# A change to a kernel

A Trainium2 kernel in raw Bass. Each change is traced through the code before it is run; then its result is given, and at the end why.

## The inputs

From the reference program:

~~~python
kernel_name = 'mk_decoder_postln_d1_seqx_r8_cbb2b7'
~~~

The reference program's inputs, by name, type and shape:

~~~text
x: float32 [32, 128, 128]
ctx_1024: float32 [32, 128, 128]
mask_Bx1xSxS2_bk1: bool [32, 1, 128, 128]
L0_attn_w_in: float32 [812, 128]
L0_attn_w_out: float32 [128, 256]
L0_attn_dt_bias: float32 [4]
L0_attn_D: float32 [4]
L0_xattn_Wq: float32 [128, 128]
L0_xattn_bq: float32 [128]
L0_xattn_Wk: float32 [128, 128]
L0_xattn_bk: float32 [128]
L0_xattn_Wv: float32 [128, 128]
L0_xattn_bv: float32 [128]
L0_xattn_Wo: float32 [128, 128]
L0_xattn_bo: float32 [128]
L0_ffn_gate_w: float32 [16, 128]
L0_ffn_gate_bias: float32 [16]
L0_ffn_Wg: float32 [16, 64, 128]
L0_ffn_Wu: float32 [16, 64, 128]
L0_ffn_Wd: float32 [16, 128, 64]
L0_ffn_Ws_g: float32 [128, 128]
L0_ffn_Ws_u: float32 [128, 128]
L0_ffn_Ws_d: float32 [128, 128]
~~~

## The kernel

This version passes the check below. Parts that the changes do not touch are left out, as marked.

~~~python
from contextlib import ExitStack
import concourse.bass as bass
from concourse import mybir
F32 = mybir.dt.float32
F32R = mybir.dt.float32r
BF16 = mybir.dt.bfloat16
U8 = mybir.dt.uint8
ALU = mybir.AluOpType
ACT = mybir.ActivationFunctionType
AX_X = mybir.AxisListType.X
P = 128
NSEQ = 32
GS = 4
NG = NSEQ // GS
GT = GS * P
D_INNER = 256
HEADS = 4
HD = D_INNER // HEADS
# ... lines 19 to 39 left out
class Sem:
    def __init__(self, ctx, nc, name, n=1, by=1):
        self.sem = ctx.enter_context(nc.semaphore(name))
        self.n, self.by = n, by
    def prime(self, eng):
        eng.sem_inc(self.sem, 2 * self.n * self.by)
    def at(self, g, k=0):
        return (g * self.n + (2 * self.n + k + 1)) * self.by
class DmaSem:
    def __init__(self, ctx, nc, name, dmas=1):
        self.sem = [ctx.enter_context(nc.semaphore(f"{name}{k}")) for k in range(2)]
        self.step = 16 * dmas
    def prime(self, eng):
        for s in self.sem:
            eng.sem_inc(s, self.step)
    def at(self, g, par):
        return g * (self.step // 2) + self.step * (4 - par) // 2
# ... lines 57 to 66 left out
    for left in range(3, -1, -1):
# ... lines 68 to 73 left out
def residual_sum(dve, g, bank, other, normed, done, res, times=1.0):
    dve.wait_ge(normed.sem, normed.at(g - 1, 3))
    dve.scalar_tensor_tensor(res[:, :, :], other, times, bank[:, :].rearrange("p (b d) -> p b d", b=GS), ALU.mult, ALU.add)\
        .then_inc(done.sem, 1)
def statistics(dve, g, done, passed, res, stats, mv):
# ... lines 79 to 82 left out
    dve.sem_inc(passed, 1)
    for b in range(GS):
        dve.bn_aggr(mv[:, b, :], stats[:, b, :]).then_inc(done.sem, 1)
def normalise_pool(pool, g, res_ready, done, res, mv, rstd, norm_c, out, out_free=None):
    pool.wait_ge(res_ready.sem, res_ready.at(g, 2 * GS))
    pool.tensor_tensor(rstd[:, :], mv[:, :, 1], norm_c[:, 0, :], ALU.add).then_inc(done.sem, 1)
# ... lines 89 to 94 left out
    pool.tensor_tensor(out, res[:, :, :], bc(rstd[:, :, None], [P, GS, P]), ALU.mult).then_inc(done.sem, 1)
# ... lines 96 to 99 left out
def projection_tensors(ctx, nc, t):
    def sb(name, shape, dt=F32):
        return ctx.enter_context(nc.sbuf_tensor(name, shape, dt))
    def sem(name, n=1):
        return Sem(ctx, nc, name, n)
# ... lines 105 to 107 left out
    a.cin = sb("cin", [P, 2, GT])
    a.c_hl, a.xT_hl = sb("c_hl", [P, 2, GT], F32R), sb("xT_hl", [P, 2, GT], F32R)
    a.part = sb("q_part", [P, 3, GT], BF16), sb("k_part", [P, 3, GT], BF16)
    a.rest = sb("rest", [P, 2, GT])
    a.dram = [nc.dram_tensor(n, (2, rows, P, GT), BF16, kind="Internal").ap() for n, rows in (("q_scratch", NP), ("k_scratch", 3))]
    a.first = sb("q_stack0", [P, XH // 2, GT], BF16), sb("k_stack0", [P, XH // 2, GT], BF16)
    a.ones = ctx.enter_context(nc.semaphore("k_stack0_ones"))
    a.mask8 = sb("mask8", [P, 2, KINDS * GT], U8)
    a.d_mask = DmaSem(ctx, nc, "mask_in")
    a.d_c, a.a_c, a.v_c = DmaSem(ctx, nc, "ctx_in"), sem("ctx_hi"), sem("ctx_lo")
    a.p_x, a.a_x, a.v_x = sem("x1T_mm"), sem("x1T_hi"), sem("x1T_lo")
    a.mm = sem("q_mm"), sem("k_mm")
    a.act, a.dve, a.third = (sem("q_act", 2), sem("k_act", 2)), (sem("q_rest"), sem("k_rest")), (sem("q_third"), sem("k_third"))
    a.stored = DmaSem(ctx, nc, "q_stored", 3), DmaSem(ctx, nc, "k_stored", 1)
    a.stacked = [[DmaSem(ctx, nc, f"{x}_stacked{h}_", n) for h in range(2)] for x, n in (("q", 2), ("k", 6))]
    return a
def context_hi(act, a, g, par):
    act.wait_ge(a.d_c.sem[par], a.d_c.at(g, par))
    act.wait_ge(a.mm[1].sem, a.mm[1].at(g - 1))
    act.activation(a.c_hl[:, 0, :], a.cin[:, par, :], ACT.Copy).then_inc(a.a_c.sem, 1)
def x1T_hi(act, a, g, bank):
    act.wait_ge(a.p_x.sem, a.p_x.at(g))
    act.wait_ge(a.mm[0].sem, a.mm[0].at(g - 1))
    act.activation(a.xT_hl[:, 0, :], bank[:, :], ACT.Copy).then_inc(a.a_x.sem, 1)
def context_lo(dve, a, g, par):
    dve.wait_ge(a.a_c.sem, a.a_c.at(g))
    dve.tensor_tensor(a.c_hl[:, 1, :], a.cin[:, par, :], a.c_hl[:, 0, :].bitcast(F32), ALU.subtract).then_inc(a.v_c.sem, 1)
def x1T_lo(dve, a, g, bank):
    dve.wait_ge(a.a_x.sem, a.a_x.at(g))
    dve.tensor_tensor(a.xT_hl[:, 1, :], bank[:, :], a.xT_hl[:, 0, :].bitcast(F32), ALU.subtract).then_inc(a.v_x.sem, 1)
def part_first(act, a, g, par, which, bank):
    act.wait_ge(a.mm[which].sem, a.mm[which].at(g))
    act.wait_ge(a.stored[which].sem[1 - par], a.stored[which].at(g - 1, 1 - par))
    act.activation(a.part[which][:, 0, :], bank[:, :], ACT.Identity, bias=a.bqk[:, which:which + 1]).then_inc(a.act[which].sem, 1)
def part_second(act, a, g, which):
    act.wait_ge(a.dve[which].sem, a.dve[which].at(g))
    act.activation(a.part[which][:, 1, :], a.rest[:, which, :], ACT.Copy).then_inc(a.act[which].sem, 1)
def part_rest(dve, a, g, which, bank):
    dve.wait_ge(a.third[which].sem, a.third[which].at(g - 1))
    dve.wait_ge(a.act[which].sem, a.act[which].at(g, 0))
    dve.scalar_tensor_tensor(a.rest[:, which, :], bank[:, :], a.bqk[:, which:which + 1], a.part[which][:, 0, :],
                             ALU.add, ALU.subtract).then_inc(a.dve[which].sem, 1)
# ... lines 150 to 155 left out
        mm = pe.transpose(bank[:, b * P:(b + 1) * P], src[:, b, :], t["ident32"][:, :])
# ... lines 157 to 161 left out
        mm = pe.matmul(bank[:, :], a.wqk_hl[:, which, w, :], src[:, v, :], start=(n == 0), stop=(n == 2))
    mm.then_inc(a.mm[which].sem, 1)
def store_parts(sp, a, g, par, which):
    sp.wait_ge(a.third[which].sem, a.third[which].at(g))
    for done in a.stacked[which]:
        sp.wait_ge(done.sem[par], done.at(g - 2, par))
    if which:
        sp.dma_start(a.dram[1][par].rearrange("r p t -> p r t"), a.part[1][:, :, :]).then_inc(a.stored[1].sem[par], 16)
        return
    for r, n, p in PAIRS:
        sp.dma_start(a.dram[0][par, r:r + n].rearrange("r p t -> p r t"), bc(a.part[0][:, p, None, :], [P, n, GT]))\
            .then_inc(a.stored[0].sem[par], 16)
def stack_k(sp, a, par, half, k_stack):
    tok = slice(half * 2 * P, half * 2 * P + 2 * P)
    rows = a.dram[1][par].rearrange("r (e j c) t -> j r e c t", e=XD, j=2)
    for j in range(2):
        for r, n in ((0, 3), (3, 2), (5, 1)):
            sp.dma_start(k_stack[64 * j + r * XD:64 * j + (r + n) * XD, :, tok],
                         rows[j][0:n].rearrange("r e c t -> (r e) c t")[:, :, tok]).then_inc(a.stacked[1][half].sem[par], 16)
def stack_q(sp, a, par, half, q_stack):
    tok = slice(half * 2 * P, half * 2 * P + 2 * P)
    rows = a.dram[0][par].rearrange("r (e j c) t -> j (r e) c t", e=XD, j=2)
    for j in range(2):
        sp.dma_start(q_stack[64 * j:64 * j + NP * XD, :, tok], rows[j][:, :, tok]).then_inc(a.stacked[0][half].sem[par], 16)
# ... lines 186 to 193 left out
def mixer(nc, t, d, psum, a):
    with ExitStack() as ctx:
        def sb(name, shape, dt=F32):
            return ctx.enter_context(nc.sbuf_tensor(name, shape, dt))
        def sem(name, n=1, by=1):
            return Sem(ctx, nc, name, n, by)
# ... lines 200 to 202 left out
        w_z = sb("w_z", [P, 2, D_INNER], F32R)
        w_x = sb("w_x", [P, 2, D_INNER], F32R)
        w_dx = sb("w_dx", [P, 2, D_INNER], F32R)
        w_out = t["w_out"]
        upto = sb("upto", [P, P])
        after = sb("after", [P, P], F32R)
        acausal = sb("acausal", [P, P], BF16)
        phase = sb("phase", [P, 1])
        soft = sb("soft", [P, NSEQ, 2 * HEADS])
        gate = sb("gate", [P, NSEQ, HEADS])
        ngate = sb("ngate", [P, NSEQ, HEADS])
        gamma = sb("gamma", [P, NSEQ, HEADS])
        beta = sb("beta", [P, NSEQ, HEADS])
        decay = sb("decay", [P, NSEQ, HEADS])
        alpha = sb("alpha", [P, NSEQ, HEADS])
        dec_hl = sb("dec_hl", [P, 2, NSEQ, HEADS])
        dec_r = sb("dec_r", [P, NSEQ, HEADS], F32R)
        half_dt = sb("half_dt", [P, NSEQ, HEADS])
        th = sb("th", [P, NSEQ, ROT])
        w_loaded, const = sem("w_loaded", 1, 16), sem("const")
# ... lines 223 to 230 stand in the diff
        s_whole, s_frac, s_trig = sem("whole_ready", 2), sem("frac_ready", 2), sem("trig_ready", 2)
        s_feat = sem("feat_mm", 6)
        s_hiz = sem("feat_act", 4)
# ... lines 234 to 240 stand in the diff
        s_mix = sem("mix_ready", GS)
        s_y = sem("y_mm", GS)
        s_yg, s_o, s_x = t["y_gated"], t["out_mm"], t["x_in"]
        c_rot = sb("c_rot", [P, 2, 2, 2, GT])
        s_zero = ctx.enter_context(nc.semaphore("x_zero_columns"))
        s_off = ctx.enter_context(nc.semaphore("c_rot_zeroed"))
        act_passed = ctx.enter_context(nc.semaphore("mixer_act_passed"))
        dve_passed = ctx.enter_context(nc.semaphore("mixer_dve_passed"))
        P0, P1, PX, PD, PG, PY0, PY1, PO = psum
        HALVES = (slice(0, NSEQ // 2), slice(NSEQ // 2, NSEQ))
        def angles(act, g):
            for k in range(2):
                act.wait_ge(s_theta.sem, s_theta.at(g, k))
                act.wait_ge(s_frac.sem, s_frac.at(g - 1, k))
                act.activation(ang[:, k, :], (P0, P1)[k][:, :], ACT.Identity, bias=phase[:, 0:1]).then_inc(s_ang.sem, 1)
        def sines(act, g):
            for k in range(2):
                act.wait_ge(s_frac.sem, s_frac.at(g, k))
                act.wait_ge(s_prod.sem, s_prod.at(g - 1, 3))
                act.activation(trig[:, k, :], frac[:, k, :], ACT.Sin, scale=TWO_PI).then_inc(s_trig.sem, 1)
        def split_hi(act, g, par):
            act.wait_ge(s_y.sem, s_y.at(g - 2, 3))
            act.sem_inc(act_passed, 1)
            act.activation(xhl[:, par, 0, :, 1:], xT[:, bass.ds(g * GS, GS), :], ACT.Copy).then_inc(s_hi.sem, 1)
        def steps_of(pool, g):
            pool.wait_ge(s_theta.sem, s_theta.at(g - 1, 1))
            for cs in range(2):
                pool.tensor_tensor(turns[:, :, :, cs, :],
                                   bc(th[:, bass.ds(g * GS, GS), None, :], [P, GS, HEADS, ROT]),
                                   bc(half_dt[:, bass.ds(g * GS, GS), :, None], [P, GS, HEADS, ROT]),
                                   ALU.mult).then_inc(s_turns.sem, 1)
# ... lines 272 to 277 stand in the diff
                dve.wait_ge(s_trig.sem, s_trig.at(g - 1, k))
                dve.tensor_tensor(frac[:, k, :], ang[:, k, :], whole[:, k, :], ALU.subtract).then_inc(s_frac.sem, 1)
        def split_lo(dve, g, par):
            dve.wait_ge(s_hi.sem, s_hi.at(g))
            dve.tensor_tensor(xhl[:, par, 1, :, 1:], xT[:, bass.ds(g * GS, GS), :], xhl[:, par, 0, :, 1:].bitcast(F32),
                              ALU.subtract)\
                .then_inc(s_lo.sem, 1)
        def theta(pe, g):
            pe.wait_ge(s_turns.sem, s_turns.at(g, 1))
            for k in range(2):
                pe.wait_ge(s_prod.sem, s_prod.at(g - 1, 6 + k))
                for b in range(GS):
                    mm = pe.matmul((P0, P1)[k][:, b * P:(b + 1) * P],
                                   turns[:, b, 2 * k:2 * k + 2, :, :].rearrange("p h c r -> p (h c r)"),
                                   upto[:, :], start=True, stop=True)
                mm.then_inc(s_theta.sem, 1)
        def features(pe, g, par, cs):
            pe.wait_ge(s_lo.sem, s_lo.at(g))
            freed = [(s_ang, 0), (s_ang, 1), (s_prod, 1), (s_prod, 3), (s_prod, 4), (s_prod, 5)]
            for c in cs:
# ... lines 298 to 301 left out
                for n, (i, v) in enumerate(((0, 0), (0, 1), (1, 0))):
                    mm = pe.matmul(bank[0:m, :], w[:, i, :], xhl[:, par, v, :, 1:], start=(n == 0), stop=(n == 2))
                mm.then_inc(s_feat.sem, 1)
        def coefficients(pool, half):
            seqs, n = HALVES[half], 7 * half
            dt, dec, hi, lo = soft[:, seqs, 0:4], decay[:, seqs, :], dec_hl[:, 0, seqs, :], dec_hl[:, 1, seqs, :]
            pool.tensor_tensor(dec, dec, dt, ALU.mult).then_inc(s_coef, 1)
            pool.wait_ge(s_coef, n + 1)
            pool.tensor_copy(dec_r[:, seqs, :], dec).then_inc(s_coef, 1)
            pool.tensor_tensor(gamma[:, seqs, :], gate[:, seqs, :], dt, ALU.mult).then_inc(s_coef, 1)
            pool.wait_ge(s_coef, n + 3)
            pool.tensor_copy(hi, dec_r[:, seqs, :].bitcast(F32)).then_inc(s_coef, 1)
            pool.tensor_tensor(ngate[:, seqs, :], dt, gamma[:, seqs, :], ALU.subtract).then_inc(s_coef, 1)
# ... lines 315 to 319 left out
        def betas(pool, half):
            seqs = HALVES[half]
            pool.wait_ge(s_alpha, half + 1)
            pool.tensor_tensor(beta[:, seqs, :], ngate[:, seqs, :], alpha[:, seqs, :], ALU.mult).then_inc(s_coef, 1)
        with ExitStack() as c1:
            w_in = c1.enter_context(nc.sbuf_tensor("w_in", [P, O_S + SMALL], F32))
            w_dx32 = c1.enter_context(nc.sbuf_tensor("w_dx32", [P, D_INNER], F32))
# ... lines 327 to 335 left out
            s_att = c1.enter_context(nc.semaphore("att_weights"))
            BIASED, DONE = (18, 36), (35, 53)
            s_xt = [c1.enter_context(nc.semaphore(f"xt_loaded{g}")) for g in range(NG)]
            s_mm = c1.enter_context(nc.semaphore("small_mm"))
            s_ev = c1.enter_context(nc.semaphore("small_copied"))
            s_act = c1.enter_context(nc.semaphore("small_act"))
            s_dve = c1.enter_context(nc.semaphore("small_dve"))
            s_pool = c1.enter_context(nc.semaphore("mixer_consts"))
            s_wl = c1.enter_context(nc.semaphore("mixer_weights"))
            s_win = c1.enter_context(nc.semaphore("w_in_loaded"))
            block = c1.enter_context(nc.Block())
            @block.sync
            def _(sp):
                sp.dma_start(w_in[:, :], d["w_inT"]).then_inc(s_win, 16)
                for g in range(NG):
                    sp.dma_start(xT[:, g * GS:(g + 1) * GS, :], d["xT"][:, g * GT:(g + 1) * GT]
# ... lines 352 to 357 left out
                sp.dma_start(a.cin[:, :, :], d["ctxT"][:, 0:2 * GT].rearrange("p (g t) -> p g t", t=GT)).then_inc(s_att, 16)
# ... lines 359 to 389 left out
            def _(pe):
                for s in (s_theta, s_feat, s_dec, s_xx, s_g, s_y, s_o):
# ... lines 392 to 407 left out
            def _(act):
# ... lines 409 to 412 left out
                for half, seqs in enumerate(HALVES):
                    for g in range(half * NG // 2, (half + 1) * NG // 2):
                        act.wait_ge(s_mm, g + 1)
                        act.activation(small[:, g * GS:(g + 1) * GS, :], psum[g % 2][:, 0:GS * SMALL], ACT.Copy).then_inc(s_ev, 1)
# ... lines 417 to 427 left out
            def _(dve):
# ... lines 429 to 433 left out
                for s in (s_lo, s_prod, s_w, s_mix, s_yg, s_whole, s_frac):
                    s.prime(dve)
                dve.memset(xhl[:, :, :, :, 0:1].bitcast(F32), 0.0).then_inc(s_zero, 1)
# ... lines 437 to 443 left out
                link(dve.tensor_tensor(w_dx32[:, :].rearrange("p (h e) -> p h e", h=HEADS),
                                       w_in[:, O_X:O_X + D_INNER].rearrange("p (h e) -> p h e", h=HEADS),
                                       bc(d_skip[:, :, None], [P, HEADS, HD]), ALU.mult))
# ... lines 447 to 449 left out
                parts += [(w_z[:, :, :], w_in[:, O_Z:O_Z + D_INNER]), (w_x[:, :, :], w_in[:, O_X:O_X + D_INNER]),
# ... lines 451 to 461 left out
                for half, seqs in enumerate(HALVES):
                    u, e, s, q, p = (x[:, seqs, :] for x in (soft, e8, s8, q8, p8))
                    dve.wait_ge(s_ev, (half + 1) * NG // 2)
                    link(dve.tensor_tensor(u, small[:, seqs, 0:8], bc(dt_bias[:, None, :], [P, NSEQ // 2, 8]), ALU.add))
                    assert steps[0] == BIASED[half], steps
                    dve.wait_ge(s_act, 4 * half + 2)
                    link(dve.tensor_scalar(gate[:, seqs, :], ngate[:, seqs, :], 1.0, None, ALU.add))
                    link(dve.reciprocal(gate[:, seqs, :], gate[:, seqs, :]))
                    dve.wait_ge(s_act, 4 * half + 4)
                    link(dve.tensor_scalar(s, e, 2.0, None, ALU.add))
                    link(dve.reciprocal(q, s))
                    link(dve.tensor_tensor(s, e, q, ALU.mult))
                    link(dve.tensor_tensor(p, s, s, ALU.mult))
                    link(dve.tensor_scalar(q, p, 1.0 / 13, None, ALU.mult))
                    for k in range(5, 0, -1):
                        link(dve.scalar_tensor_tensor(q, q, 1.0 / (2 * k + 1), p, ALU.add, ALU.mult))
                    link(dve.scalar_tensor_tensor(q, q, 1.0, s, ALU.add, ALU.mult))
                    link(dve.tensor_scalar(p, u, 0.0, None, ALU.max))
                    link(dve.scalar_tensor_tensor(u, q, 2.0, p, ALU.mult, ALU.add))
                    link(dve.tensor_scalar(half_dt[:, seqs, :], soft[:, seqs, 0:4], 0.5, None, ALU.mult))
                    link(dve.tensor_scalar(decay[:, seqs, :], soft[:, seqs, 4:8], -1.0, -A_FLOOR, ALU.mult, ALU.min))
                    assert steps[0] == DONE[half], steps
                fractions(dve, 0)
        xres = sb("xres0", [P, GS, P]), t["xres1"]
        b_rot = sb("b_rot", [P, 2, 2, GT])
        plain = sb("plain", [PLAIN, 2, 2, 2, GT], F32R)
        tz = sb("tz", [P, 2, 2, GT])
# ... lines 489 to 495 stand in the diff
        x1 = t["x1"]
        s_res, s_x1 = t["x1_res"], t["x1_out"]
# ... lines 498 to 513 stand in the diff
                    sp.wait_ge(a.ones, 1)
                    sp.wait_ge(a.stored[1].sem[0], a.stored[1].at(0, 0))
                    for half in range(2):
                        stack_k(sp, a, 0, half, a.first[1])
                    store_parts(sp, a, 1, 1, 1)
# ... lines 519 to 534 stand in the diff
                    act.wait_ge(s_yg.sem, s_yg.at(g - 1, k))
                    act.activation(tz[:, 0, k, :], (P0, P1)[k][:, :], ACT.Tanh, scale=0.5).then_inc(s_hiz.sem, 1)
            def group(g, par, left):
                if left:
                    split_hi(act, g + 1, 1 - par)
                for b in range(GS):
                    act.wait_ge(s_dec.sem, s_dec.at(g, b))
                    act.wait_ge(s_mix.sem, s_mix.at(g, b - 2))
                    act.activation(expo[:, b % 2, :, :], PD[:, :], ACT.Exp).then_inc(s_exp.sem, 1)
                    if left and b == 0:
                        angles(act, g + 1)
                    if not left and b == 0:
                        x1T_hi(act, a, 0, P0)
                        part_first(act, a, 0, 0, 1, P1)
                    if not left and b == 1:
                        part_second(act, a, 0, 1)
                        context_hi(act, a, 1, 1)
                        part_first(act, a, 0, 0, 0, P0)
                    if not left and b == 2:
                        part_second(act, a, 0, 0)
                        part_first(act, a, 1, 1, 1, P1)
                    if not left and b == 3:
                        part_second(act, a, 1, 1)
# ... lines 558 to 572 stand in the diff
            for s in (s_x1, *a.third):
                s.prime(pool)
            def ramps(g, bs):
                for b in bs:
                    pool.wait_ge(s_dec.sem, s_dec.at(g, b - 2))
                    for v in range(2):
                        pool.tensor_tensor(ramp[:, b % 2, v, :, :], bc(upto[:, None, :], [P, HEADS, P]),
                                           bc(dec_hl[:, v, bass.ds(g * GS + b, 1), :].rearrange("p o h -> p (o h)")[:, :, None],
                                              [P, HEADS, P]), ALU.mult).then_inc(s_ramp.sem, 1)
            def group(g, par, left):
                ramps(g, (2, 3))
                if left:
                    ramps(g + 1, (0, 1))
                if left == 2:
                    steps_of(pool, g + 2)
                if left:
                    normalise_pool(pool, g, s_res, s_x1, res, mv, rstd, norm_c, x1[:, bass.ds(g * GS, GS), :])
                if not left:
                    for group_, which in ((0, 1), (0, 0), (1, 1)):
                        part_third(pool, a, group_, which)
# ... lines 593 to 600 left out
        def _(dve):
            for s in (s_res, a.v_c, a.v_x, *a.dve):
                s.prime(dve)
            def rotate(g, par):
                dve.wait_ge(s_g.sem, s_g.at(g - 2, GS - 1))
                dve.wait_ge(s_feat.sem, s_feat.at(g, 0))
                for k in range(2):
                    dve.wait_ge(s_trig.sem, s_trig.at(g, k))
                    dve.tensor_tensor(b_rot[:, par, k, :], P0[:, :], trig[:, k, :], ALU.mult).then_inc(s_prod.sem, 1)
                dve.wait_ge(s_feat.sem, s_feat.at(g, 1))
                for k in range(2):
                    dve.tensor_tensor(c_rot[0:64, par, k, 0, :], P1[0:64, :], trig[0:64, k, :], ALU.mult)
                    dve.tensor_tensor(c_rot[64:P, par, k, 1, :], P1[64:P, :], trig[64:P, k, :], ALU.mult).then_inc(s_prod.sem, 1)
            def plain_lo(g, par):
                for k in range(2):
                    dve.wait_ge(s_hiz.sem, s_hiz.at(g, k))
                    dve.tensor_tensor(plain[:, par, k, 1, :], (P0, P1)[k][0:PLAIN, :], plain[:, par, k, 0, :].bitcast(F32),
                                      ALU.subtract).then_inc(s_prod.sem, 1)
            def gates(g):
                for k in range(2):
                    dve.wait_ge(s_hiz.sem, s_hiz.at(g, 2 + k))
                    dve.wait_ge(s_yg.sem, s_yg.at(g - 1, k))
# ... lines 623 to 637 stand in the diff
                for b in range(GS):
                    if b:
                        inputs_of(g, b)
                    dve.wait_ge(s_g.sem, s_g.at(g, b))
                    dve.wait_ge(s_exp.sem, s_exp.at(g, b))
                    dve.wait_ge(s_y.sem, s_y.at(g, b - 2))
                    dve.tensor_tensor(mix[:, b % 2, :, :], PG[:, :].rearrange("p (h t) -> p h t", h=HEADS),
                                      expo[:, b % 2, :, :], ALU.mult).then_inc(s_mix.sem, 1)
                    if left and b == 0:
                        fractions(dve, g + 1)
                    if not left and b == 0:
                        x1T_lo(dve, a, 0, P0)
                        part_rest(dve, a, 0, 1, P1)
                    if not left and b == 1:
                        context_lo(dve, a, 1, 1)
                        part_rest(dve, a, 0, 0, P0)
                    if not left and b == 2:
                        part_rest(dve, a, 1, 1, P1)
                    if not left and b == 3:
                        x1T_lo(dve, a, 1, P0)
                    if left and b == 1:
                        rotate(g + 1, 1 - par)
                    if left and b == 2:
                        plain_lo(g + 1, 1 - par)
                dve.wait_ge(s_y.sem, s_y.at(g, 3))
                dve.wait_ge(s_o.sem, s_o.at(g - 1))
                dve.wait_ge(s_prod.sem, s_prod.at(g, 7))
                for k in range(2):
                    dve.scalar_tensor_tensor(y[:, k, :], tz[:, 1, k, :], 0.5, (PY0, PY1)[k][:, :], ALU.mult, ALU.mult)\
                        .then_inc(s_yg.sem, 1)
                if left:
                    gates(g + 1)
                    inputs_of(g + 1, 0)
                    if left == 1:
                        context_lo(dve, a, 0, 0)
# ... lines 673 to 683 stand in the diff
        def _(pe):
            for s in (a.p_x, *a.mm):
                s.prime(pe)
            def front(g, par, b):
                pe.wait_ge(s_ramp.sem, s_ramp.at(g, 2 * b + 1))
                pe.wait_ge(s_exp.sem, s_exp.at(g, b - 1))
                for v in range(2):
# ... lines 691 to 705 stand in the diff
                    pe.matmul(PG[:, :], plain[:, par, 0, a, tok], bc(plain[:, par, 1, v, None, tok], [PLAIN, HEADS, P]),
                              start=(n == 0), stop=False, skip_group_check=True)
                for k in range(2):
                    mm = pe.matmul(PG[:, 2 * k * P:(2 * k + 2) * P], b_rot[:, par, k, tok], c_rot[:, par, k, :, tok],
                                   start=False, stop=True, skip_group_check=True)
# ... lines 711 to 717 stand in the diff
                    for n, (a, v) in enumerate(((0, 0), (0, 1), (1, 0))):
                        pe.matmul((PY0, PY1)[k][:, :], w_dx[:, a, k * P:(k + 1) * P], xhl[:, par, v, :, 1:],
                                  start=(n == 0), stop=False, skip_group_check=True)
            def back(g, b):
                pe.wait_ge(s_mix.sem, s_mix.at(g, b))
                pe.wait_ge(s_w.sem, s_w.at(g, 3 * b + 2))
                for h in range(HEADS):
                    mm = pe.matmul((PY0, PY1)[h // 2][64 * (h % 2):64 * (h % 2) + 64, b * P:(b + 1) * P],
                                   w_tok[:, b % 2, h * HD:(h + 1) * HD], mix[:, b % 2, h, :],
                                   start=False, stop=True, skip_group_check=True)
                mm.then_inc(s_y.sem, 1)
            def group(g, par, left):
                if left:
                    theta(pe, g + 1)
                skip(g, par)
                if not left:
                    pe.wait_ge(s_prod.sem, s_prod.at(g, 7))
                    pe.wait_ge(s_x1.sem, s_x1.at(0, 3))
                    transpose_x1(pe, a, t, x1[:, 0:GS, :], P0)
                    project(pe, a, 0, 1, P1)
# ... lines 738 to 744 stand in the diff
                        project(pe, a, 0, 0, P0)
                    if not left and b == 2:
                        pe.wait_ge(a.dve[1].sem, a.dve[1].at(0))
                        project(pe, a, 1, 1, P1)
                if not left:
                    pe.wait_ge(a.dve[0].sem, a.dve[0].at(0))
                    transpose_x1(pe, a, t, x1[:, GS:2 * GS, :], P0)
                if left:
                    features(pe, g + 1, 1 - par, (4, 5))
                if left:
                    front(g + 1, 1 - par, 0)
                back(g, GS - 1)
                if not left:
                    pe.wait_ge(a.dve[1].sem, a.dve[1].at(1))
                    project(pe, a, 1, 0, P1)
                if left:
# ... lines 761 to 766 stand in the diff
def attention(nc, t, d, psum, a, e):
    NROW = NP * XD
    UNITS = 4
    DIAG = P + XD
    with ExitStack() as ctx:
        def sb(name, shape, dt=F32):
            return ctx.enter_context(nc.sbuf_tensor(name, shape, dt))
        def sem(name, n=1, by=1):
            return Sem(ctx, nc, name, n, by)
        def raw(name):
            return ctx.enter_context(nc.semaphore(name))
        w_v, w_o, b_v, b_o, cin = t["w_v"], t["w_o"], t["b_v"], t["b_o"], a.cin
        neg_i = sb("neg_i", [P, P], BF16)
        zeros = sb("zeros", [P, P])
        ones_s = sb("ones_s", [P, GS * UNITS, 2, 16])
        pick_s = sb("pick_s", [P, GS, P])
        mask8 = a.mask8
        mask = sb("mask", [P, 2, GS, KINDS, P], BF16)
        xs = sb("xs", [P, 2, GS, P])
        q_stack, k_stack = ((first, sb(n, [P, XH // 2, GT], BF16)) for first, n in zip(a.first, ("q_stack1", "k_stack1")))
# ... lines 787 to 790 left out
        nmT = sb("nmT", [48, GT], BF16)
# ... lines 792 to 797 left out
        d_mask, d_xs = a.d_mask, DmaSem(ctx, nc, "x1_staged")
        d_c, (d_q, d_k) = a.d_c, a.stacked
# ... lines 800 to 814 left out
        sp_passed, act_passed, dve_passed, pe_passed = raw("att_sp_passed"), raw("att_act_passed"), raw("att_dve_passed"), raw("att_pe_passed")
# ... lines 816 to 822 left out
        def _(sp):
            for s in (d_xs, d_xs):
                s.prime(sp)
            def loads(g, par):
                sp.wait_ge(p_v.sem, p_v.at(g - 2))
                sp.dma_start(cin[:, par, :], d["ctxT"][:, bass.ds(g * GT, GT)]).then_inc(d_c.sem[par], 16)
# ... lines 829 to 831 left out
                sp.dma_start(mask8[:, par, :].bitcast(mybir.dt.int32), d["mask"][:, bass.ds(g * GT, GT)])\
                    .then_inc(d_mask.sem[par], 16)
            def stacks(g, par, half):
                sp.wait_ge(a.stored[1].sem[par], a.stored[1].at(g, par))
                sp.sem_inc(sp_passed, 1)
                sp.wait_ge(p_t.sem, p_t.at(g - 2, 8 * half + 7))
                stack_k(sp, a, par, half, k_stack[par])
                sp.wait_ge(a.stored[0].sem[par], a.stored[0].at(g, par))
# ... lines 840 to 856 left out
        def _(pool):
# ... lines 858 to 860 left out
            def masks(g, par, bs):
                pool.wait_ge(d_mask.sem[par], d_mask.at(g, par))
                for b in bs:
                    pool.wait_ge(p_t.sem, p_t.at(g - 2, 4 * b + 3))
                    pool.sem_inc(pool_passed, 1)
                    pool.tensor_copy(mask[:, par, b, :, :].rearrange("p k t -> p (k t)"),
                                     mask8[:, par, b * KINDS * P:(b + 1) * KINDS * P]).then_inc(g_mask.sem, 1)
            def context_lo(g, par):
                pool.wait_ge(a.a_c.sem, a.a_c.at(g))
                pool.tensor_tensor(a.c_hl[:, 1, :], a.cin[:, par, :], a.c_hl[:, 0, :].bitcast(F32), ALU.subtract)\
                    .then_inc(a.v_c.sem, 1)
            def biased(g):
                pool.wait_ge(v_res.sem, v_res.at(g - 1, 0))
                pool.tensor_tensor(xb[:, :, :], x1[:, bass.ds(g * GS, GS), :], bc(b_o[:, None, :], [P, GS, P]), ALU.add)\
# ... lines 875 to 925 left out
        def _(act):
            for s in (a_exp, a_mt, a_ctx, *d_m, *d_ms, e.a_x, e.a_l, e.a_c, e.a_f):
# ... lines 928 to 934 left out
            def store_max(g, par, half):
# ... lines 936 to 938 left out
                act.activation(nmT[:, tok], PO[:, :].bitcast(BF16)[0:48, tok], ACT.Copy).then_inc(a_mt.sem, 1)
                act.wait_ge(a_mt.sem, a_mt.at(g, half))
                act.sem_inc(act_passed, 1)
# ... lines 942 to 951 left out
            def context(g):
                act.wait_ge(p_u.sem, p_u.at(g, GS - 1))
                act.wait_ge(p_o.sem, p_o.at(g - 1))
                act.activation(ctxT[:, :, :].rearrange("p b t -> p (b t)"), U0[:, :], ACT.Copy).then_inc(a_ctx.sem, 1)
# ... lines 956 to 999 left out
        def _(dve):
# ... lines 1001 to 1003 left out
            def values(g, par, bank=PF):
                dve.wait_ge(p_v.sem, p_v.at(g))
                dve.wait_ge(p_u.sem, p_u.at(g - 2, GS - 1))
                for b in range(GS):
                    dst = v_d[:, par, b, :].rearrange("p (i c) -> p i c", i=UNITS)[:, :, 0:P]\
                        .rearrange("p i (c e) -> p i c e", e=4 * XD)[:, :, :, 0:XD]
                    dve.tensor_tensor(dst, bank[:, b * P:(b + 1) * P].rearrange("p (c i e) -> p i c e", c=4, i=4),
                                      b_v[:, :].rearrange("p (c i e) -> p i c e", c=4, i=4), ALU.add).then_inc(v_v.sem, 1)
# ... lines 1012 to 1025 left out
            def split_maxima(g, half):
                bs = slice(2 * half, 2 * half + 2)
                part = lambda r: npart[:, bs, :, r, :]
                of = lambda tile: tile[:, bs, :].rearrange("p b (j c) -> p b j c", j=2)
                dve.wait_ge(v_max.sem, v_max.at(g, 8 * half + 7))
                dve.wait_ge(p_mt.sem, p_mt.at(g - 1, half))
                dve.tensor_copy(part(0), of(nmax)).then_inc(v_split.sem, 1)
                dve.wait_ge(v_split.sem, v_split.at(g, 4 * half))
                dve.tensor_tensor(of(nrest), of(nmax), part(0), ALU.subtract).then_inc(v_split.sem, 1)
                dve.wait_ge(v_split.sem, v_split.at(g, 4 * half + 1))
                dve.tensor_copy(part(1), of(nrest)).then_inc(v_split.sem, 1)
                dve.wait_ge(v_split.sem, v_split.at(g, 4 * half + 2))
                dve.tensor_tensor(part(2), of(nrest), part(1), ALU.subtract).then_inc(v_split.sem, 1)
# ... lines 1039 to 1041 left out
            def norm(g):
# ... lines 1043 to 1045 left out
                dve.tensor_tensor(flat, flat, U1[:, :], ALU.mult).then_inc(v_norm.sem, 1)
# ... lines 1047 to 1111 left out
        def _(pe):
# ... lines 1113 to 1131 left out
            def stacked(g, par, half):
# ... lines 1133 to 1151 left out
            def scores(g, par, b, p):
                pe.wait_ge(v_max.sem, v_max.at(g, 4 * b + 2 * p - 1))
                masked((SS0, SS1), par, b, 2)
                products((SS0, SS1), q_stack, k_stack, NROW, par, b, p, p_s)
# ... lines 1156 to 1159 left out
            def both(g, par, b, left, p):
# ... lines 1161 to 1163 left out
                if left:
                    if b % 2 == 0 and p == 0:
                        stacked(g + 1, 1 - par, b // 2)
                    scores(g + 1, 1 - par, b, p)
            def weigh(g, par, b, k):
# ... lines 1169 to 1174 left out
                elif b == 0:
# ... lines 1176 to 1188 left out
                elif k or b == GS - 1:
# ... lines 1190 to 1195 left out
            def max_rows(g, half, freed):
                pe.wait_ge(v_split.sem, v_split.at(g, 4 * half + 3))
                pe.wait_ge(*freed)
                pe.sem_inc(pe_passed, 1)
# ... lines 1200 to 1258 left out
            stacked(0, 0, 0)
# ... lines 1260 to 1266 left out
            stacked(0, 0, 1)
# ... lines 1268 to 1279 left out
def expert_tensors(ctx, nc, t, psum, a):
    def sb(name, shape, dt=F32):
        return ctx.enter_context(nc.sbuf_tensor(name, shape, dt))
    def sem(name, n=1):
        return Sem(ctx, nc, name, n)
# ... lines 1285 to 1293 left out
    e.before = sb("before", [P, 4, 4])
    e.xT_hl = [sb("xT_hl_c0", [P, 2, GT], F32R)]
    e.cwT = [sb(f"cwT{k}", [P, GT], F32R) for k in range(2)]
# ... lines 1297 to 1307 left out
    e.loaded, e.steps, e.dve_passed = (ctx.enter_context(nc.semaphore(n)) for n in
# ... lines 1309 to 1311 left out
    e.a_x, e.a_l, e.a_c, e.a_f = sem("x2T_hi"), sem("logit_tanh"), sem("cwT_ready"), sem("x2T_f32")
# ... lines 1313 to 1315 left out
    before, steps = e.before, e.steps
# ... lines 1317 to 1346 left out
def x2T_hi(act, e, g, par):
# ... lines 1348 to 1350 left out
    act.activation(e.xT32[:, :], e.PF[:, :], ACT.Copy).then_inc(e.a_f.sem, 1)
    act.wait_ge(e.p_u.sem, e.p_u.at(g - 2, NC - 1))
    act.wait_ge(e.a_f.sem, e.a_f.at(g))
    act.activation(e.xT_hl[par][:, 0, :], e.xT32[:, :], ACT.Copy).then_inc(e.a_x.sem, 1)
# ... lines 1355 to 1358 left out
def copy_weights(act, e, g, par):
    act.wait_ge(e.p_c.sem, e.p_c.at(g))
    act.wait_ge(e.p_w.sem, e.p_w.at(g - 2, CHUNKS - 1))
    act.activation(e.cwT[par][0:32, :], e.PF[0:32, :], ACT.Copy).then_inc(e.a_c.sem, 1)
def x2T_lo(dve, e, g, par):
    dve.wait_ge(e.a_x.sem, e.a_x.at(g))
    dve.tensor_tensor(e.xT_hl[par][:, 1, :], e.xT32[:, :], e.xT_hl[par][:, 0, :].bitcast(F32), ALU.subtract).then_inc(e.v_x.sem, 1)
def expert_scores(dve, e, g):
    dve.wait_ge(e.a_l.sem, e.a_l.at(g))
    dve.wait_ge(e.v_sel.sem, e.v_sel.at(g - 1, 11))
    dve.tensor_scalar(e.score[:, :, :], e.th16[:, :, :], 0.5, 0.5, ALU.mult, ALU.add).then_inc(e.v_sc.sem, 1)
    dve.wait_ge(e.v_sc.sem, e.v_sc.at(g, 0))
    dve.wait_ge(e.v_grp.sem, e.v_grp.at(g - 1, 1))
    dve.tensor_tensor(e.biased[:, :, :], e.score[:, :, :], bc(e.bias[:, None, :], [P, GS, EXPERTS]), ALU.add)\
        .then_inc(e.v_sc.sem, 1)
def rank_groups(dve, e, g):
# ... lines 1375 to 1381 left out
    step(2, dve.tensor_tensor(e.sum2[:, :, :], e.hi2[:, :, :], e.lo2[:, :, :], ALU.add))
    step(3, dve.tensor_tensor(e.cross[:, :], e.hi2[:, :, 0], e.hi2[:, :, 1], ALU.add))
# ... lines 1384 to 1389 left out
    step(8, dve.tensor_tensor(e.tie[:, :, :, :], e.tie[:, :, :, :], bc(e.before[:, None, :, :], [P, GS, 4, 4]), ALU.mult))
    step(9, dve.tensor_tensor(e.above[:, :, :, :], e.above[:, :, :, :], e.tie[:, :, :, :], ALU.max))
    step(10, dve.tensor_tensor(e.tie[:, :, :, 0:2], e.above[:, :, :, 0:2], e.above[:, :, :, 2:4], ALU.add))
    step(11, dve.tensor_tensor(e.rank[:, :, :], e.tie[:, :, :, 0], e.tie[:, :, :, 1], ALU.add))
    dve.wait_ge(e.v_sel.sem, e.v_sel.at(g - 1, 0))
    step(12, dve.tensor_scalar(e.penalty[:, :, :], e.rank[:, :, :], 2.0, -1.0e30, ALU.is_ge, ALU.mult))
def select_experts(dve, e, g):
# ... lines 1397 to 1400 left out
    step(0, dve.tensor_tensor(e.open_[:, :, 0:EXPERTS].rearrange("p b (q e) -> p b q e", q=4),
                              e.biased[:, :, :].rearrange("p b (q e) -> p b q e", q=4),
                              bc(e.penalty[:, :, :, None], [P, GS, 4, 4]), ALU.add))
    dve.sem_inc(e.dve_passed, 1)
# ... lines 1405 to 1408 left out
    dve.sem_inc(e.dve_passed, 1)
# ... lines 1410 to 1412 left out
def share_weights(dve, e, g):
# ... lines 1414 to 1417 left out
    step(11, dve.tensor_tensor(e.chosen[:, :, :], e.chosen[:, :, :], e.score[:, :, :], ALU.mult))
    step(12, dve.tensor_reduce(e.wsum[:, :], e.chosen[:, :, :], AX_X, ALU.add))
    step(13, dve.tensor_scalar(e.wsum[:, :], e.wsum[:, :], 1e-20, None, ALU.add))
    step(14, dve.reciprocal(e.wsum[:, :], e.wsum[:, :]))
    step(15, dve.scalar_tensor_tensor(e.cw[:, :, :], e.chosen[:, :, :], SCALE, bc(e.wsum[:, :, None], [P, GS, EXPERTS]),
                                      ALU.mult, ALU.mult))
# ... lines 1424 to 1428 left out
        mm = pe.transpose(e.PF[:, b * P:(b + 1) * P], src[:, b, :], e.ident32[:, :])
# ... lines 1430 to 1433 left out
        mm = pe.matmul(e.PF[:, b * EXPERTS:(b + 1) * EXPERTS], e.xT32[:, b * P:(b + 1) * P], e.wg_raw[:, :], start=True, stop=True)
# ... lines 1435 to 1439 left out
        mm = pe.transpose(e.PF[0:32, b * P:(b + 1) * P],
                          e.cw_hl[:, b, :, :].rearrange("p v e -> p (v e)").bitcast(F32), e.ident32[:, :])
    mm.then_inc(e.p_c.sem, 1)
def experts(nc, t, d, out, psum, e):
    with ExitStack() as ctx:
        def sb(name, shape, dt=F32):
            return ctx.enter_context(nc.sbuf_tensor(name, shape, dt))
        def sem(name, n=1, by=1):
            return Sem(ctx, nc, name, n, by)
        def raw(name):
            return ctx.enter_context(nc.semaphore(name))
        w_up, w_down, spread, xT_hl, cwT = e.w_up, e.w_down, e.spread, e.xT_hl, e.cwT
        xT_hl.append(sb("xT_hl_c1", [P, 2, GT], F32R))
        xs = sb("xs_c", [P, 2, GS, P])
        sg = sb("sg", [P, 2, GT])
        gu = sb("gu", [P, 2, GT])
        hid = sb("hid", [P, NC, GT])
# ... lines 1457 to 1460 left out
        p_x, p_u, p_w, a_c = e.p_x, e.p_u, e.p_w, e.a_c
# ... lines 1462 to 1465 left out
        GG, UU, WW, PF, PO = psum[0:2], psum[2:4], psum[4:6], psum[6], psum[7]
        block = ctx.enter_context(nc.Block())
        @block.sync
        def _(sp):
            d_x.prime(sp)
            sp.sem_inc(d_x.sem[0], 16)
# ... lines 1472 to 1518 left out
        def _(dve):
            for s in (v_gu, v_hid, v_res):
                s.prime(dve)
            def hidden(g, par, c):
# ... lines 1523 to 1529 left out
                dve.tensor_tensor(dst, sg[:, k, :], UU[k][:, :], ALU.mult).then_inc(v_gu.sem, 1)
                if c:
                    dve.wait_ge(v_gu.sem, v_gu.at(g, c))
                    dve.wait_ge(p_w.sem, p_w.at(g, c - 1))
                    dve.tensor_tensor(hid[:, c, :], gu[:, k, :], WW[(c - 1) % 2][:, :], ALU.mult).then_inc(v_hid.sem, 1)
# ... lines 1535 to 1557 left out
        def _(pe):
            for s in (p_g, p_d):
                s.prime(pe)
            def x2T(g, par):
                pe.wait_ge(d_x.sem[par], d_x.at(g, par))
                pe.wait_ge(a_c.sem, a_c.at(g - 1))
                transpose_x2(pe, e, xs[:, par])
            def up(g, par, c):
# ... lines 1566 to 1571 left out
                if c:
                    pe.wait_ge(a_c.sem, a_c.at(g))
# ... lines 1574 to 1605 left out
def build(nc, d, out):
    with ExitStack() as ctx:
        psum = [ctx.enter_context(nc.psum_tensor(f"bank{k}", [P, 512], F32)) for k in range(8)]
# ... lines 1609 to 1615 left out
        t["y"] = ctx.enter_context(nc.sbuf_tensor("y", [P, 2, GT], F32))
        t["xres1"] = ctx.enter_context(nc.sbuf_tensor("xres1", [P, GS, P], F32))
        t["y_gated"], t["out_mm"], t["x_in"] = Sem(ctx, nc, "y_gated", 2), Sem(ctx, nc, "out_mm"), DmaSem(ctx, nc, "x_in")
        for name, shape in (("res", [P, GS, P]), ("stats", [P, GS, 6]), ("mv", [P, GS, 2]), ("rstd", [P, GS])):
            t[name] = ctx.enter_context(nc.sbuf_tensor(name, shape, F32))
        for x in ("x1", "x2"):
            t[x + "_res"], t[x + "_out"] = Sem(ctx, nc, x + "_sum_ready", 1 + 2 * GS), Sem(ctx, nc, x + "_ready", 4)
# ... lines 1623 to 1661 left out
~~~

## The check

Each version is built for the chip and then run in the instruction-level simulator with its race detector on. The run must end, and the outputs must be finite and agree with the reference within bounds. A version can fail by a data race, a semaphore race, a deadlock, NaN or inf, wrong values, a read of memory that it has not written, or a refusal by the build. The simulator fills memory that was never written with NaN and refuses most reads of bytes that still belong to an earlier tile.

## Change 1, to the kernel above

~~~diff
--- before.py
+++ after.py
@@ -223,8 +223,9 @@
         wprep = sem("wprep")
         xhl = sb("xhl", [P, 2, 2, GS, P + 1], F32R)
         turns = sb("turns", [P, GS, HEADS, 2, ROT])
-        ang, whole, frac = sb("ang", [P, 2, GT]), sb("whole", [P, 2, GT]), sb("frac", [P, 2, GT])
+        ang, frac = sb("ang", [P, 2, GT]), sb("frac", [P, 2, GT])
         trig = sb("trig", [P, 2, GT])
+        whole = trig
         s_hi, s_lo = sem("x_hi"), sem("x_lo")
         s_coef, s_alpha = (ctx.enter_context(nc.semaphore(n)) for n in ("coefficients_pool", "alpha_ready"))
         s_turns, s_theta, s_ang = sem("turns_ready", 2), sem("theta_mm", 2), sem("ang_ready", 2)
@@ -234,7 +235,9 @@
         s_prod = sem("feat_dve", 8)
         s_ramp = sem("ramp_ready", 8)
         s_dec = sem("decay_mm", GS)
-        s_xx = sem("x_mm", GS)
+        s_xx, s_xe = sem("x_mm", GS), sem("x_copied", GS)
+        s_shift = [Sem(ctx, nc, f"x_shifted{k}", 2, 16) for k in range(2)]
+        s_row0 = ctx.enter_context(nc.semaphore("x_shifted_row0"))
         s_g = sem("g_mm", GS)
         s_exp = sem("expo_ready", GS)
         s_w = sem("w_ready", 3 * GS)
@@ -272,6 +275,7 @@
         def fractions(dve, g):
             for k in range(2):
                 dve.wait_ge(s_ang.sem, s_ang.at(g, k))
+                dve.wait_ge(s_prod.sem, s_prod.at(g - 1, 3))
                 dve.tensor_scalar(whole[:, k, :], ang[:, k, :], ROUND, -ROUND, ALU.add, ALU.add).then_inc(s_whole.sem, 1)
             for k in range(2):
                 dve.wait_ge(s_whole.sem, s_whole.at(g, k))
@@ -489,7 +493,9 @@
         ramp = sb("ramp", [P, 2, 2, HEADS, P], F32R)
         expo = sb("expo", [P, 2, HEADS, P])
         mix = sb("mix", [P, 2, HEADS, P])
-        xg = sb("xg", [P, 2, D_INNER])
+        x_tok = sb("x_tok", [P, 2, D_INNER])
+        x_sh = sb("x_sh", [P, 2, D_INNER])
+        xg = sb("xg", [P, D_INNER])
         w_tok = sb("w_tok", [P, 2, D_INNER])
         y = t["y"]
         res, stats, mv, rstd = t["res"], t["stats"], t["mv"], t["rstd"]
@@ -498,16 +504,25 @@
         block = ctx.enter_context(nc.Block())
         @block.sync
         def _(sp):
-            for s in (s_x, a.d_c, a.d_mask, *a.stored, *a.stacked[0], *a.stacked[1]):
+            for s in (s_x, *s_shift, a.d_c, a.d_mask, *a.stored, *a.stacked[0], *a.stacked[1]):
                 s.prime(sp)
             a.d_c.prime(sp)
             for g in range(2):
                 sp.dma_start(a.mask8[:, g, :].bitcast(mybir.dt.int32), d["mask"][:, g * GT:(g + 1) * GT])\
                     .then_inc(a.d_mask.sem[g], 16)
+            def shift(g, b):
+                sp.wait_ge(s_xe.sem, s_xe.at(g, b))
+                sp.wait_ge(s_w.sem, s_w.at(g, 3 * b - 5))
+                sp.dma_start(x_sh[1:P, b % 2, :], x_tok[0:P - 1, b % 2, :]).then_inc(s_shift[b % 2].sem, 16)
             def group(g, par, left):
                 sp.wait_ge(s_res.sem, s_res.at(g - 2, 0))
                 sp.dma_start(xres[par][:, :, :], d["x"].rearrange("(b t) d -> t b d", t=P)[:, bass.ds(g * GS, GS), :])\
                     .then_inc(s_x.sem[par], 16)
+                for b in (2, 3):
+                    shift(g, b)
+                if left:
+                    for b in range(2):
+                        shift(g + 1, b)
                 if not left:
                     store_parts(sp, a, 0, 0, 1)
                     store_parts(sp, a, 0, 0, 0)
@@ -519,16 +534,23 @@
                     sp.wait_ge(a.stored[0].sem[0], a.stored[0].at(0, 0))
                     for half in range(2):
                         stack_q(sp, a, 0, half, a.first[0])
+            for b in range(2):
+                shift(0, b)
             pairs(sp, group)
         @block.scalar
         def _(act):
-            for s in (a.a_c, a.a_x, *a.act):
+            for s in (s_xe, a.a_c, a.a_x, *a.act):
                 s.prime(act)
             def plain_hi(g, par):
                 for k in range(2):
                     act.wait_ge(s_feat.sem, s_feat.at(g, 2 + k))
                     act.wait_ge(s_g.sem, s_g.at(g - 2, GS - 1))
                     act.activation(plain[:, par, k, 0, :], (P0, P1)[k][0:PLAIN, :], ACT.Copy).then_inc(s_hiz.sem, 1)
+            def copy_tokens(g, b):
+                act.wait_ge(s_xx.sem, s_xx.at(g, b))
+                act.wait_ge(s_w.sem, s_w.at(g, 3 * b - 6))
+                act.wait_ge(s_shift[b % 2].sem, s_shift[b % 2].at(g, b // 2 - 1))
+                act.activation(x_tok[:, b % 2, :], PX[:, 0:D_INNER], ACT.Copy).then_inc(s_xe.sem, 1)
             def gates(g):
                 for k in range(2):
                     act.wait_ge(s_feat.sem, s_feat.at(g, 4 + k))
@@ -558,15 +580,22 @@
                         x1T_hi(act, a, 1, P0)
                     if left and b == 1:
                         sines(act, g + 1)
+                    if b in (1, 2):
+                        copy_tokens(g, b + 1)
+                    if left and b == 3:
+                        copy_tokens(g + 1, 0)
                     if left and b == 2:
                         plain_hi(g + 1, 1 - par)
                 if left:
                     gates(g + 1)
+                    copy_tokens(g + 1, 1)
                 if left == 1:
                     context_hi(act, a, 0, 0)
             alphas(act, 1)
             plain_hi(0, 0)
             gates(0)
+            copy_tokens(0, 0)
+            copy_tokens(0, 1)
             pairs(act, group)
         @block.gpsimd
         def _(pool):
@@ -623,15 +652,16 @@
                     dve.scalar_tensor_tensor(tz[:, 1, k, :], tz[:, 0, k, :], 1.0, (P0, P1)[k][:, :], ALU.add, ALU.mult)\
                         .then_inc(s_prod.sem, 1)
             def inputs_of(g, b):
-                dve.wait_ge(s_xx.sem, s_xx.at(g, b))
                 heads = lambda ap: ap.rearrange("p (h e) -> p h e", h=HEADS)
                 of = lambda co: bc(co[:, bass.ds(g * GS + b, 1), :].rearrange("p o h -> p (o h)")[:, :, None], [P, HEADS, HD])
+                dve.wait_ge(s_xe.sem, s_xe.at(g, b))
+                dve.wait_ge(s_y.sem, s_y.at(g, b - 2))
+                dve.tensor_tensor(heads(w_tok[:, b % 2, :]), heads(x_tok[:, b % 2, :]), of(gamma), ALU.mult).then_inc(s_w.sem, 1)
+                dve.wait_ge(s_shift[b % 2].sem, s_shift[b % 2].at(g, b // 2))
                 dve.wait_ge(s_w.sem, s_w.at(g, 3 * b - 1))
-                dve.tensor_tensor(heads(xg[:, 0, :]), heads(PX[:, 0:D_INNER]), of(gamma), ALU.mult).then_inc(s_w.sem, 1)
-                dve.tensor_tensor(heads(xg[:, 1, :]), heads(PX[:, D_INNER:]), of(beta), ALU.mult).then_inc(s_w.sem, 1)
+                dve.tensor_tensor(heads(xg[:, :]), heads(x_sh[:, b % 2, :]), of(beta), ALU.mult).then_inc(s_w.sem, 1)
                 dve.wait_ge(s_w.sem, s_w.at(g, 3 * b + 1))
-                dve.wait_ge(s_y.sem, s_y.at(g, b - 2))
-                dve.tensor_tensor(w_tok[:, b % 2, :], xg[:, 0, :], xg[:, 1, :], ALU.add).then_inc(s_w.sem, 1)
+                dve.tensor_tensor(w_tok[:, b % 2, :], w_tok[:, b % 2, :], xg[:, :], ALU.add).then_inc(s_w.sem, 1)
             def group(g, par, left):
                 if left:
                     split_lo(dve, g + 1, 1 - par)
@@ -673,11 +703,13 @@
                     dve.wait_ge(s_o.sem, s_o.at(g))
                     dve.wait_ge(s_x.sem[par], s_x.at(g, par))
                     residual_dve(dve, g, PO, xres[par][:, :, :], s_x1, s_res, dve_passed, res, stats, mv)
+            dve.memset(x_sh[0:1, :, :], 0.0).then_inc(s_row0, 1)
             dve.wait_ge(s_off, 1)
             rotate(0, 0)
             plain_lo(0, 0)
             gates(0)
             dve.wait_ge(s_coef, 14)
+            dve.wait_ge(s_row0, 1)
             inputs_of(0, 0)
             pairs(dve, group)
         @block.tensor
@@ -691,15 +723,17 @@
                     pe.matmul(PD[:, :], after[:, :], ramp[:, b % 2, v, :, :], start=(v == 0), stop=False)
                 pe.matmul(PD[:, :], ident[:, :], bc(acausal[:, None, :], [P, HEADS, P]), start=False, stop=True)\
                     .then_inc(s_dec.sem, 1)
-                pe.wait_ge(s_w.sem, s_w.at(g, 3 * b - 2))
-                tokens(par, b, 0)
-            def tokens(par, b, shift):
+            def tokens(g, par, b):
+                pe.wait_ge(s_xe.sem, s_xe.at(g, b - 1))
                 for n, (a, v) in enumerate(((0, 0), (0, 1), (1, 0))):
-                    mm = pe.matmul(PX[:, shift * D_INNER:(shift + 1) * D_INNER], xhl[:, par, a, b, 1 - shift:P + 1 - shift],
-                                   w_x[:, v, :], start=(n == 0), stop=(n == 2))
-                return mm
-            def scores(g, par, b):
-                tokens(par, b, 1).then_inc(s_xx.sem, 1)
+                    mm = pe.matmul(PX[:, 0:D_INNER], xhl[:, par, a, b, 1:], w_x[:, v, :], start=(n == 0), stop=(n == 2))
+                mm.then_inc(s_xx.sem, 1)
+            def scores(g, par, b, left):
+                if b < GS - 1:
+                    tokens(g, par, b + 1)
+                elif left:
+                    pe.wait_ge(s_lo.sem, s_lo.at(g + 1))
+                    tokens(g + 1, 1 - par, 0)
                 pe.wait_ge(s_mix.sem, s_mix.at(g, b - 1))
                 tok = slice(b * P, (b + 1) * P)
                 for n, (a, v) in enumerate(((0, 0), (0, 1), (1, 0))):
@@ -711,7 +745,7 @@
                 mm.then_inc(s_g.sem, 1)
             def first_scores(g, par):
                 pe.wait_ge(s_prod.sem, s_prod.at(g, 5))
-                scores(g, par, 0)
+                scores(g, par, 0, 2)
             def skip(g, par):
                 for k in range(2):
                     pe.wait_ge(s_yg.sem, s_yg.at(g - 1, k))
@@ -738,7 +772,7 @@
                 for b in range(1, GS):
                     front(g, par, b)
                     back(g, b - 1)
-                    scores(g, par, b)
+                    scores(g, par, b, left)
                     if left and b < 3:
                         features(pe, g + 1, 1 - par, (2 * b - 2, 2 * b - 1))
                     if not left and b == 1:
@@ -761,6 +795,7 @@
                     first_scores(g + 1, 1 - par)
                     mixer_output(pe, t, g, PO)
             features(pe, 0, 0, range(2, 6))
+            tokens(0, 0, 0)
             front(0, 0, 0)
             first_scores(0, 0)
             pairs(pe, group)
~~~

### Trace

1. The diff, hunk by hunk.
   - `whole` becomes an alias of `trig`.
   - New semaphores: `s_xe` (n=4), two `s_shift` (n=2, by=16), `s_row0`.
   - `fractions` gains a wait on `s_prod.at(g - 1, 3)`.
   - `x_tok` and `x_sh` are added, and `xg` is halved.
   - SP primes `s_shift`, defines `shift`, and issues shifts in each group and before `pairs`.
   - ACT primes `s_xe`, defines `copy_tokens` and places its calls.
   - DVE `inputs_of` reads `x_tok`/`x_sh` instead of PX, and a memset covers row 0 of `x_sh`.
   - PE `tokens` writes only the first half of PX, one block ahead, under `s_xe`.

2. Does the alias let `whole` overwrite live `trig`? `fractions(g+1)` writes `trig[:, k, :]` after `s_prod.at(g, 3)`. `rotate(g)` is the reader of `trig`, and its increments are indices 0 to 3, so all its reads are done. ACT's `sines` writes the same bytes after `s_frac.at(g, k)`, which is incremented by the subtraction that read `whole`. For g=0 the wait is -8+16+3+1 = 12 against a prime of 16. The new wait closes this.

3. Space: 4 KiB per partition goes with `whole`, 2+2 KiB comes with `x_tok` and `x_sh`, and 1 KiB goes with `xg`. The later scope shrinks by 1 KiB. No sum is needed.

4. Values: `x_sh[1:P]` takes `x_tok[0:P - 1]`, and row 0 is zeroed by the memset behind `s_row0`. This equals the former product on `xhl` columns 0 to P-1, whose column 0 was zero. The DMA is SBUF to SBUF with partitions in dim 0. PX is copied by ACT, which the Trainium skill's PSUM page allows to read PSUM. The DMA never touches PSUM.

5. Slot reuse of `x_tok`: `copy_tokens(g, b)` waits for `s_w.at(g, 3 * b - 6)`, the gamma product of block b-2, and for `s_shift[b % 2].at(g, b // 2 - 1)`, the previous DMA on that slot. For (0,0) these are 19 against a prime of 24, and 64 against a prime of 64. For (0,2) the shift wait is 80, the DMA of block 0. Both readers are covered.

6. Slot reuse of `x_sh`: `shift` waits for `s_w.at(g, 3 * b - 5)`, index 3(b-2)+1, which is the beta product that read the slot. Could two DMAs on one `s_shift` be in flight and blur the count? The next shift needs `s_xe.at(g, b)`, whose copy waited for the previous DMA's full count. One DMA at a time per semaphore, so that suspicion closes.

7. `inputs_of`: the first product writes `w_tok` after `s_y.at(g, b - 2)`. `xg` is rewritten after `s_w.at(g, 3 * b - 1)`, the previous add. The add waits for 3b+1, so both products are complete. Same-engine dependencies have their waits.

8. PX: `tokens(g, par, b)` waits for `s_xe.at(g, b - 1)`. At (0,0) that is 8, the prime. Block 1 is issued in `first_scores`, block 2 in `scores(g, 1)`, block 3 in `scores(g, 2)`, and the next group's block 0 in `scores(g, 3)` after `s_lo.at(g + 1)`. Single buffering of PX is ordered both ways.

9. Progress in a middle group, g=3. ACT copies block 2 after exp 1, block 3 after exp 2, group 4 block 0 after exp 3, and group 4 block 1 after `gates(4)`. PE's `scores(3, 1)` needs xe(3,1), copied at the end of ACT's group 2. `scores(3, 2)` needs xe(3,2), copied at b=1. `plain_hi(4)` follows copy 3, and that needs xx(3,3), issued at the start of `scores(3, 2)`, before `features` 2 and 3. SP's four shifts follow the same order as the copies. No cycle appears while `left` is nonzero.

10. The last group, g=7, left=0, has extra projection work. SP's order there is the xres load, `for b in (2, 3): shift(g, b)`, then `store_parts(sp, a, 0, 0, 1)`. So the first K store is queued behind `shift(7, 3)`, which waits for `s_xe.at(7, 3)` = 28+8+4 = 40.

11. ACT at b=1 of that group: exp 1, `part_second(0, 1)`, `context_hi`, `part_first(act, a, 0, 0, 0, P0)`, then `copy_tokens(7, 2)`. That `part_first` waits for `stored[0].sem[1].at(-1, 1)`. With step 48 this is -24+72 = 48, the prime. The copy is reached, `s_xe` becomes 39, and `shift(7, 2)` can run.

12. ACT at b=2: exp 2, `part_second(act, a, 0, 0)`, `part_first(act, a, 1, 1, 1, P1)`, and only then, under `if b in (1, 2)`, `copy_tokens(7, 3)`. What does this `part_first` wait for? With g=1, par=1, which=1 it runs `act.wait_ge(a.stored[1].sem[0], a.stored[1].at(0, 0))`. K has dmas=1, so step is 16 and the value is 0 + 16*4//2 = 32.

13. Who brings `stored[1].sem[0]` to 32? The prime in this block gives 16, since only `a.d_c` is primed a second time. The other 16 come from `store_parts(sp, a, 0, 0, 1)`, the par 0 K store. By step 10 that DMA sits behind `shift(7, 3)` on SP.

14. Could `s_xe` reach 40 another way? It is incremented only by `copy_tokens`: a prime of 8 plus 32 copies makes exactly 40, and the 32nd is `copy_tokens(7, 3)`. ACT issues its waits in program order, so that copy cannot pass `part_first(1, 1, 1)`. The cycle is: ACT waits for the K store, SP holds the K store behind the wait for `s_xe` = 40, and `s_xe` stays at 39 behind ACT's wait. The printed ACT and SP lines are contiguous here. DVE then stalls at `inputs_of(7, 3)`, and PE at `scores(7, 3)` or before it.

15. Weighing: the new buffers, PX and the alias are ordered by their waits, and no race or stale read comes earlier. The cycle in the last mixer group involves no timing choice, because every queue order in it is fixed. The forecast is a hang in group 7, when SP and ACT block each other between `shift(7, 3)` and the second K `part_first`.

Verdict before the run: it deadlocks (chance of passing: 3 in 100).

### Result

The version deadlocked.

~~~text
DeadlockException: Deadlock detected!
simulate(): machine quiescent with 8 timeline(s) still parked — deadlock:
  Core 0: SP waits for ACT, ACT waits for SP.
  The program has branches, so an instruction said to be still to come may never run.
  Core 0: SP is stuck at I-547 (EventSemaphore, just before kernel.py:516): x_copied (Sem157) is 39 and must be >= 40. ACT I-959 (Activation, kernel.py:553) would add 1, but comes 2 instructions after I-955, where ACT is stuck.
  Core 0: ACT is stuck at I-955 (Activation, kernel.py:141): k_stored0 (Sem120) is 16 and must be >= 32. SP I-552 (DMACopy, kernel.py:169) would add 16, but comes 3 instructions after I-547, where SP is stuck; 2 more instructions would add to it.
  Core 0: PL is stuck at I-1267 (TensorTensor, kernel.py:152): k_act (Sem113) is 6 and must be >= 8. ACT I-955 (Activation, kernel.py:141) would add 1, but ACT is stuck at it; 9 more instructions would add to it.
  Core 0: PE is stuck at I-2629 (EventSemaphore, just before kernel.py:759): mix_ready (Sem164) is 39 and must be >= 40. DVE I-1928 (TensorTensor, kernel.py:674) would add 1, but comes 7 instructions after I-1916, where DVE is stuck.
  Core 0: DVE is stuck at I-1916 (TensorScalarPtr, kernel.py:148): k_act (Sem113) is 6 and must be >= 7. ACT I-955 (Activation, kernel.py:141) would add 1, but ACT is stuck at it; 9 more instructions would add to it.
~~~

## Trying a fix

Steps 12 to 14 found it: SP stuck with x_copied at 39 needing 40, ACT stuck with k_stored0 at 16 needing 32. The copy must precede `part_first(act, a, 1, 1, 1, P1)`; moving it keeps both shifts ahead of the stores on SP.

~~~diff
--- before.py
+++ after.py
@@ -573,4 +573,6 @@
                         context_hi(act, a, 1, 1)
                         part_first(act, a, 0, 0, 0, P0)
+                    if b in (1, 2):
+                        copy_tokens(g, b + 1)
                     if not left and b == 2:
                         part_second(act, a, 0, 0)
@@ -581,6 +583,4 @@
                     if left and b == 1:
                         sines(act, g + 1)
-                    if b in (1, 2):
-                        copy_tokens(g, b + 1)
                     if left and b == 3:
                         copy_tokens(g + 1, 0)
~~~

`copy_tokens(7, 3)` now needs only the product from `scores(7, 2)`, the gamma product of block 1 and its earlier shift. None needs the second K part, so SP passes `shift(7, 3)` and stores K. In earlier groups the block 2 copy now precedes `sines`; its product depends on `mix(g, 0)`, not on the sines. Counts and space are unchanged. The remaining risk is a fault in the last group that the hang hid. Chance of passing: 88 in 100.

The patched version passed the check.

The run confirms that moving the copy ahead of `part_first(act, a, 1, 1, 1, P1)` ends the hang, and no second fault showed; the patched version was not run on a chip. The patch cures the fault. It gives up issuing `sines` and that `part_first` ahead of a copy's waits. "The copy must precede" is false: SP could instead issue `store_parts(sp, a, 0, 0, 1)` before `shift(7, 3)`.

## Why change 1 failed

The deciding rule is that two in-order queues must not each hold, behind a wait, the work that the other waits for. Before the change DVE read PX itself, and SP had no wait for a token copy by ACT ahead of the first K store. That store still depended on ACT through Pool, by way of `a.third[1]`, but only for the parts of group 0, which ACT makes before `part_first(act, a, 1, 1, 1, P1)`.

By the code the cycle needs only that each queue keeps its wait order, so a chip would hang too (not run). The Trainium skill's page on debugging hangs lists an unsatisfiable set of semaphore waits as a cause.

The trace in hindsight. The forecast of the trace was right, and by the reported cause. Steps 10, 12 and 13 and the cycle in step 14 decided it, and their counts hold. Step 11's 48 and step 5's 19, 64 and 80 also recount. The last sentence of step 14 is false in both halves, which leaves the verdict untouched. "DVE then stalls at `inputs_of(7, 3)`" is false, since the message puts DVE earlier, at `part_rest` for the K projection, waiting for `k_act` to reach 7. "PE at `scores(7, 3)` or before it" is false too: PE waits for `mix_ready` to reach 40, which is `s_mix.at(7, 3)` in `back(7, 3)`, after `scores(7, 3)`, whose own wait on `s_mix` is for 39. The patched version left all of these waits as they were and changed the place of the copies on ACT.

To carry over. When a change puts a new wait ahead of existing work on one in-order queue, follow by hand each group whose order differs, such as the last one here, and check whether the engine that must meet the wait first needs, directly or through other engines, the work now queued behind it.
